# A change to a kernel

A Trainium2 kernel in Tile for eight cores. Each change is traced through the code before it is run; then its result is given, and at the end why.

## The reference

~~~python
import numpy as np
import jax
import jax.numpy as jnp
def _softmax(x, axis=-1):
    return jax.nn.softmax(x, axis=axis)
def _gelu(x):
    return jax.nn.gelu(x, approximate=True)
def _silu(x):
    return jax.nn.silu(x)
def _sigmoid(x):
    return jax.nn.sigmoid(x)
def _layernorm(x, axis=-1, eps=1e-05):
    m = jnp.mean(x, axis=axis, keepdims=True)
    v = jnp.var(x, axis=axis, keepdims=True)
    return (x - m) / jnp.sqrt(v + eps)
def _scatter_add(tgt, idx, src, axis=0):
    return tgt.at[idx].add(src)
def _segment_sum(src, seg, n):
    return jax.ops.segment_sum(src, seg, n)
kernel_name = 'mk_macaron_d1_jaxref_r8_c54fbb'
def setup_float32(seed: int=0):
    np.random.seed(seed)
    _w = jnp.asarray
    def _L0_attn_setup():
        import jax, jax.numpy as jnp
        import numpy as np
        key = jax.random.key(0)
        ks = jax.random.split(key, 5)
        B, T, D = (4, 512, 128)
        x = jax.random.normal(ks[0], (B, T, D), dtype=jnp.float32)
        Wqkv = jax.random.normal(ks[1], (D, 3 * D), dtype=jnp.float32) * D ** (-0.5)
        bqkv = jax.random.normal(ks[2], (3 * D,), dtype=jnp.float32) * 0.02
        Wout = jax.random.normal(ks[3], (D, D), dtype=jnp.float32) * D ** (-0.5)
        bout = jax.random.normal(ks[4], (D,), dtype=jnp.float32) * 0.02
        return {'x': x, 'Wqkv': Wqkv, 'bqkv': bqkv, 'Wout': Wout, 'bout': bout}
    _L0_attn_in = _L0_attn_setup()
    def _L0_ffn_setup():
        import jax, jax.numpy as jnp
        import numpy as np
        N_EMBD = 128
        NUM_EXPERTS = 8
        TOP_K = 2
        D_FF = 4 * N_EMBD
        B, S = (4, 256)
        key = jax.random.key(0)
        ks = jax.random.split(key, 7)
        scale = lambda fan_in: 1.0 / np.sqrt(fan_in)
        x = jax.random.normal(ks[0], (B, S, N_EMBD), dtype=jnp.float32)
        W_router = jax.random.normal(ks[1], (N_EMBD, NUM_EXPERTS), dtype=jnp.float32) * scale(N_EMBD)
        b_router = jnp.zeros((NUM_EXPERTS,), dtype=jnp.float32)
        W1 = jax.random.normal(ks[2], (NUM_EXPERTS, N_EMBD, D_FF), dtype=jnp.float32) * scale(N_EMBD)
        b1 = jnp.zeros((NUM_EXPERTS, D_FF), dtype=jnp.float32)
        W2 = jax.random.normal(ks[3], (NUM_EXPERTS, D_FF, N_EMBD), dtype=jnp.float32) * scale(D_FF)
        b2 = jnpp = jnp.zeros((NUM_EXPERTS, N_EMBD), dtype=jnp.float32)
        return {'x': x, 'W_router': W_router, 'b_router': b_router, 'W1': W1, 'b1': b1, 'W2': W2, 'b2': b2}
    _L0_ffn_in = _L0_ffn_setup()
    _d = {'L0_attn_x': _L0_attn_in['x'], 'L0_attn_Wqkv': _L0_attn_in['Wqkv'], 'L0_attn_bqkv': _L0_attn_in['bqkv'], 'L0_attn_Wout': _L0_attn_in['Wout'], 'L0_attn_bout': _L0_attn_in['bout'], 'L0_ffn_W_router': _L0_ffn_in['W_router'], 'L0_ffn_b_router': _L0_ffn_in['b_router'], 'L0_ffn_W1': _L0_ffn_in['W1'], 'L0_ffn_b1': _L0_ffn_in['b1'], 'L0_ffn_W2': _L0_ffn_in['W2'], 'L0_ffn_b2': _L0_ffn_in['b2']}
    _x0 = _d['L0_attn_x']
    _d['L0_attn_x'] = jax.random.normal(jax.random.fold_in(jax.random.key(0), 1), (4, 512, 128), dtype=_x0.dtype)
    del _x0
    return _d
def reference_float32(L0_attn_x, L0_attn_Wqkv, L0_attn_bqkv, L0_attn_Wout, L0_attn_bout, L0_ffn_W_router, L0_ffn_b_router, L0_ffn_W1, L0_ffn_b1, L0_ffn_W2, L0_ffn_b2):
    def _L0_attn_ref(x, Wqkv, bqkv, Wout, bout):
        import jax, jax.numpy as jnp
        import numpy as np
        qkv = jnp.einsum('btd,de->bte', x, Wqkv) + bqkv
        q, k, v = jnp.split(qkv, 3, axis=-1)
        q = q / jnp.linalg.norm(q, axis=-1, keepdims=True)
        k = k / jnp.linalg.norm(k, axis=-1, keepdims=True)
        kv = jnp.sum(k * v, axis=-2, keepdims=True)
        out = q * kv
        return jnp.einsum('btd,de->bte', out, Wout) + bout
    def _L0_ffn_ref(x, W_router, b_router, W1, b1, W2, b2):
        import jax, jax.numpy as jnp
        import numpy as np
        N_EMBD = 128
        NUM_EXPERTS = 8
        TOP_K = 2
        D_FF = 4 * N_EMBD
        B, S = (4, 256)
        Bv, Sv, D = x.shape
        flat_x = x.reshape(-1, D)
        T = flat_x.shape[0]
        logits = flat_x @ W_router + b_router
        top_vals, top_idx = jax.lax.top_k(logits, TOP_K)
        neg_inf = jnp.full_like(logits, -jnp.inf)
        sparse_logits = neg_inf.at[jnp.arange(T)[:, None], top_idx].set(top_vals)
        router_weights = jax.nn.softmax(sparse_logits, axis=-1)
        final_output = jnp.zeros_like(flat_x)
        for e in range(NUM_EXPERTS):
            expert_mask = jnp.any(top_idx == e, axis=-1)
            h = jax.nn.relu(flat_x @ W1[e] + b1[e])
            y = h @ W2[e] + b2[e]
            w = router_weights[:, e] * expert_mask.astype(x.dtype)
            final_output = final_output + y * w[:, None]
        return final_output.reshape(Bv, Sv, D)
    x = L0_attn_x
    x = x + 0.5 * _L0_ffn_ref(_layernorm(x, axis=-1), L0_ffn_W_router, L0_ffn_b_router, L0_ffn_W1, L0_ffn_b1, L0_ffn_W2, L0_ffn_b2)
    x = x + _L0_attn_ref(_layernorm(x, axis=-1), L0_attn_Wqkv, L0_attn_bqkv, L0_attn_Wout, L0_attn_bout)
    x = x + 0.5 * _L0_ffn_ref(_layernorm(x, axis=-1), L0_ffn_W_router, L0_ffn_b_router, L0_ffn_W1, L0_ffn_b1, L0_ffn_W2, L0_ffn_b2)
    return x
_drawn_inputs = setup_float32
def setup_float32(seed=0):
    import zlib
    import numpy as np
    out = dict(_drawn_inputs(seed))
    spreads = {'L0_ffn_b_router': (0.0, 0.1), 'L0_ffn_b1': (0.0, 0.1), 'L0_ffn_b2': (0.0, 0.1)}
    factors = {'L0_attn_bqkv': 2.812}
    for name, (base, spread) in spreads.items():
        noise = np.random.default_rng([zlib.crc32(name.encode()), seed]).standard_normal(out[name].shape)
        drawn = base * np.exp(spread * noise) if base else spread * noise
        out[name] = jnp.asarray(drawn.astype(out[name].dtype))
    for name, factor in factors.items():
        out[name] = (out[name] * factor).astype(out[name].dtype)
    return out
def setup_inputs():
    return {k: jnp.asarray(v).astype(jnp.bfloat16) for k, v in setup_float32(0).items()}
def reference(**inputs):
    out = reference_float32(**{k: v.astype(jnp.float32) for k, v in inputs.items()})
    return jax.tree.map(lambda v: v.astype(jnp.bfloat16), out)
~~~

## The kernel

This version passes the check below.

~~~python
from concourse import mybir, bass
from concourse.libnrt import PhysicalAddress, get_dma_mask_from_physical, logical_to_physical_core_id
from concourse.masks import make_identity
BF = mybir.dt.bfloat16
F32 = mybir.dt.float32
ET = mybir.EngineType
POOL = ET.Pool
SP = ET.SP
A = mybir.ActivationFunctionType
ALU = mybir.AluOpType
AX = mybir.AxisListType
ALL = [list(range(8))]
E, D, FF, C = 8, 128, 512, 4
RESERVE = {"H": 3, "Y": 2, "S": 1, "T": 1, "U": 1, "O": 1, "B": 1, "F": 1}
BIAS = (4000, 0)
PEN = (0, 0)
OFF = {}
DELTA = {}
FORCE = {}
SEED, NOISE, LOOK = 1, 0, 250
ORDER = (
    "5D 15P 16P 0D 6D 17D 53P 7A 9D 55P 14A 8A 54D 12A 10P 13G 57P 56A 11D 1P 59P 29D 58A 3D 2D 39P 40P 30D 4D 31A 60D 61P 41A 36A 18P 38A 74P 32A 37G 33D "
    "62A 63P 19D 42P 65P 75D 64A 71P 34P 67P 66A 20D 35D 86P 21D 72D 76P 22A 77P 87A 136P 23D 43D 73P 24D 78A 44D 80P 25D 26G 45D 68A 83P 97D 79P 98D 84A "
    "88P 137D 89P 81A 27P 85P 99D 154P 46A 102D 82P 90A 101D 139P 47D 28D 155A 92P 48D 100D 104P 50G 151P 93D 140A 91P 49D 138P 94A 103D 51P 148P 152A 105D "
    "69P 52D 95P 106D 149A 96P 162D 169P 142P 107D 70A 141P 170D 131G 143A 108P 111D 150P 112D 163D 109A 145P 115G 113A 110P 166D 114A 144P 146A 116D 156P "
    "164D 118A 147P 117D 157P 168D 120A 153P 119D 121A 165D 158A 122P 159A 123D 160P 167D 124G 161P 125D 171D 126A 129P 132D 130A 195G 172P 133D 127A 175D "
    "128A 134P 173A 176D 135D 177A 179G 174P 200D 178A 210P 201D 180D 202A 204D 211A 189D 203A 182A 212P 181D 205P 209A 193P 207A 206D 190A 213D 208G 194D "
    "223P 184A 214D 183D 191A 244P 215D 185A 192A 224D 216A 186P 241P 245A 229P 187D 242A 217D 225P 188G 218D 238P 219D 230A 220G 243P 196D 249D 247P 246A "
    "226P 197D 239A 221P 255D 198P 235P 222D 227A 199D 231P 240P 260D 236A 270P 261D 254D 256P 262A 248P 264D 232P 271A 251D 263A 269A 272P 267A 265P 233A "
    "237P 268G 273D 266D 228P 274D 295P 275D 253D 301P 276A 234P 296A 277D 257D 292P 302A 278D 297P 279D 280G 250D 286P 293A 313D 303P 252D 287A 281P 294P "
    "315D 283P 282D 312D 288P 284A 289P 310D 316P 298P 290A 285P 317D 304P 258D 299A 291P 309D 259G 305A 300P 311D 306A 307P 314D 308P 318D 319G "
)
BB2 = 0
STEP, ZT = 390, 3
NACC = (2, 1, 1, 1)
LN2 = 0.6931471805599453
def input_shard_spec():
    return {"L0_attn_x": ("core_a", ("core_b", "hbm"), None)}
def peer(arm, r):
    lg = arm.logical
    ph = logical_to_physical_core_id(lg - lg % 8 + r, arm.node_id_4, trn_type="TRN2")
    pa = PhysicalAddress.from_phys(ph)
    return pa.pnc, pa.rid, get_dma_mask_from_physical(arm.pa.phys, ph)
def quarters(m):
    bits = [i for i in range(16) if m >> i & 1]
    k = len(bits) // 4
    return [sum(1 << i for i in bits[j * k:(j + 1) * k]) for j in range(4)]
LAT = {
    "P": {"P": 0, "A": 197, "D": 197, "G": 300},
    "A": {"P": 187, "A": 150, "D": 152, "G": 160},
    "D": {"P": 181, "A": 128, "D": 127, "G": 155},
    "G": {"P": 190, "A": 150, "D": 160, "G": 96},
}
WARM_AT, THROTTLE_AT = 4990, 8400
def pe_time(cols, t):
    if t < WARM_AT:
        return cols * 0.833
    if t < THROTTLE_AT:
        return cols * 0.4167 + 2.5 * max(1, cols // 128)
    return cols * 0.516
class Plan:
    def __init__(self, pools):
        self.ops = []
        self.pools = pools
        self.users = {}
        self.base = 0
        self.tag = ''
        self.accs = {}
        self.acc = {}
    def op(self, engs, fn, deps=(), rel=0, alloc=None, use=(), extra=0, bias=0, chain=None, tail=0):
        i = len(self.ops)
        deps = [d for d in deps if d is not None]
        self.ops.append(dict(tag=self.tag, engs=engs, fn=fn, deps=deps, rel=rel, alloc=alloc, use=list(use), extra=extra, chain=chain, tail=tail, bias=bias + self.base + OFF.get(self.tag, 0)))
        for k in use:
            self.users.setdefault(k, []).append(i)
        return i
    def replay(self):
        ops = self.ops
        free = {e: 0.0 for e in "PADG"}
        done, eng, slot, start, kend = {}, {}, {}, {}, {}
        slots = {p: [(0.0, None)] * k for p, k in self.pools.items()}
        left = {k: len(v) for k, v in self.users.items()}
        accs = {c: [None] * k for c, k in self.accs.items()}
        order = []
        for w in ORDER.split():
            i, e = int(w[:-1]), w[-1]
            o = ops[i]
            t = max([o["rel"], free[e]] + [done[d] + LAT[eng[d]][e] + ops[d]["extra"] + (79 if e == "D" and o["use"] and eng[d] == "D" else 0) for d in o["deps"]])
            if o["chain"]:
                v = accs[o["chain"]]
                j = min(range(len(v)), key=lambda j: -1 if v[j] is None else done[v[j]])
                self.acc[i] = (j, v[j] is None)
                t = max(t, 0 if v[j] is None else done[v[j]] + 206)
                v[j] = i
            if o["alloc"]:
                p, k = o["alloc"]
                st, si = min((s[0], j) for j, s in enumerate(slots[p]) if s[1] is None)
                t = max(t, st)
                slots[p][si] = (0.0, k)
                slot[k] = (p, si)
            d = o["engs"][e]
            d = d[0] if isinstance(d, tuple) else d
            start[i], eng[i] = t, e
            done[i] = free[e] = t + (pe_time(d, t) if e == "P" else d)
            for k in o["use"]:
                left[k] -= 1
                kend[k] = max(kend.get(k, 0), done[i])
                if left[k] == 0:
                    p, j = slot[k]
                    slots[p][j] = (kend[k] + 187, None)
            order.append(i)
        assert len(order) == len(ops)
        order.sort(key=lambda i: (start[i], done[i]))
        return order, start, done, eng, slot
    def run(self):
        ops = self.ops
        n = len(ops)
        succ = [[] for _ in range(n)]
        for i, o in enumerate(ops):
            for d in o["deps"]:
                succ[d].append(i)
        def dur(i, e, t):
            v = ops[i]["engs"][e]
            v = v[0] if isinstance(v, tuple) else v
            return pe_time(v, t) if e == "P" else v
        def pen(i, e):
            v = ops[i]["engs"][e]
            return v[1] if isinstance(v, tuple) else 0
        bl = [0.0] * n
        for i in reversed(range(n)):
            o = ops[i]
            best = min(dur(i, e, 1e9) for e in o["engs"])
            tail = 0
            for s in succ[i]:
                lat = min(LAT[e][f] for e in o["engs"] for f in ops[s]["engs"])
                tail = max(tail, lat + bl[s])
            bl[i] = best + o["extra"] + tail + o["tail"]
        bl = [b + o["bias"] for b, o in zip(bl, ops)]
        z = SEED
        for i in range(n):
            bl[i] += DELTA.get(i, 0)
            z = (z * 1103515245 + 12345) & 0x7fffffff
            bl[i] += NOISE * (z / 0x7fffffff - 0.5)
        free = {e: 0.0 for e in "PADG"}
        done, eng, slot, start = {}, {}, {}, {}
        slots = {p: [(0.0, None)] * k for p, k in self.pools.items()}
        left = {k: len(v) for k, v in self.users.items()}
        accs = {c: [None] * k for c, k in self.accs.items()}
        kend = {}
        need = [len(o["deps"]) for o in ops]
        ready = [i for i in range(n) if not need[i]]
        rtime = {}
        order = []
        while ready:
            cand = []
            for i in ready:
                o = ops[i]
                si, st = None, 0.0
                if o["alloc"]:
                    p = o["alloc"][0]
                    fr = [(s[0], j) for j, s in enumerate(slots[p]) if s[1] is None]
                    if len(fr) < RESERVE[o["alloc"][1][0]]:
                        continue
                    st, si = min(fr)
                engs = (FORCE[i],) if i in FORCE and FORCE[i] in o["engs"] else o["engs"]
                for e in engs:
                    r = rtime.get((i, e))
                    if r is None:
                        r = max([o["rel"]] + [done[d] + LAT[eng[d]][e] + ops[d]["extra"] + (79 if e == "D" and o["use"] and eng[d] == "D" else 0) for d in o["deps"]])
                        rtime[i, e] = r
                    t = max(r, st, free[e])
                    if o["chain"]:
                        t = max(t, min(-1 if d is None else done[d] + 206 for d in accs[o["chain"]]))
                    cand.append((t, t + dur(i, e, t), i, e, si))
            assert cand, "no operation can run"
            best = {}
            for c in cand:
                if c[2] not in best or c[1] + pen(c[2], c[3]) < best[c[2]][1] + pen(c[2], best[c[2]][3]):
                    best[c[2]] = c
            picks = []
            for e in "PADG":
                ce = [c for c in best.values() if c[3] == e]
                if not ce:
                    continue
                m = min(c[0] for c in ce)
                top = max((c for c in ce if c[0] <= m + LOOK), key=lambda c: (bl[c[2]], -c[2]))
                fill = [c for c in ce if c[1] <= top[0] + 30 and c[2] != top[2]]
                if top[0] > m and fill:
                    top = max(fill, key=lambda c: (bl[c[2]], -c[2]))
                picks.append(top)
            t, f, i, e, si = min(picks, key=lambda c: (c[0], -bl[c[2]]))
            o = ops[i]
            ready.remove(i)
            for j in succ[i]:
                need[j] -= 1
                if not need[j]:
                    ready.append(j)
            start[i], done[i], eng[i], free[e] = t, f, e, f
            if o["chain"]:
                v = accs[o["chain"]]
                j = min(range(len(v)), key=lambda j: -1 if v[j] is None else done[v[j]])
                self.acc[i] = (j, v[j] is None)
                v[j] = i
            if o["alloc"]:
                p, k = o["alloc"]
                slots[p][si] = (0.0, k)
                slot[k] = (p, si)
            for k in o["use"]:
                left[k] -= 1
                kend[k] = max(kend.get(k, 0), f)
                if left[k] == 0:
                    p, j = slot[k]
                    slots[p][j] = (kend[k] + 187, None)
            order.append(i)
        assert len(order) == n
        order.sort(key=lambda i: (start[i], done[i]))
        return order, start, done, eng, slot
def kernel(tc, ins, outs):
    nc = tc.nc
    x = ins["L0_attn_x"]
    out = outs[0]
    with (
        tc.sbuf_pool(name="cst", bufs=1) as cst,
        tc.psum_pool(name="ps", bufs=1) as psp,
    ):
        cnt = [0]
        def sb(shape, dt, name):
            cnt[0] += 1
            return cst.tile(shape, dt, name=f"{name}_{cnt[0]}")
        xa = sb([128, 2, D], BF, "xa")
        xb = [xa[:, t, :] for t in range(2)]
        w1 = sb([128, E, FF], BF, "w1")
        w1p = sb([128, E, FF], BF, "w1p")
        w2 = sb([128, E, C * D], BF, "w2")
        wr = sb([128, E], BF, "wr")
        wrh = sb([128, E], BF, "wrh")
        wrl = sb([128, E], BF, "wrl")
        wrf = sb([128, E], F32, "wrf")
        brb = sb([128, E], BF, "brb")
        b2r = sb([E, D], BF, "b2r")
        boutb = sb([128, D], BF, "boutb")
        wqkv = sb([128, 3 * D], BF, "wqkv")
        wqc = sb([128, 3 * D], BF, "wqc")
        bqb = sb([128, 3 * D], BF, "bqb")
        wout = sb([128, D], BF, "wout")
        nc.scalar.preload_act_table_set("natural_log_exp_and_others")
        nc.sync.dma_start(out=xa[:, 0, :], in_=x[0].rearrange("(p i) d -> i p d", i=4))
        for lo, hi in ((0, 1), (1, 2), (2, 3), (3, 4), (4, 5), (5, 6), (6, 7), (7, 8)):
            nc.sync.dma_start(out=w1[:, lo:hi, :], in_=ins["L0_ffn_W1"][lo:hi].rearrange("e d f -> d e f"))
            if lo == 3:
                nc.sync.dma_start(out=xa[:, 1, :], in_=x[1].rearrange("(p i) d -> i p d", i=4))
        for lo, hi in ((0, 1), (1, 2), (2, 4), (4, 6), (6, 7), (7, 8)):
            nc.sync.dma_start(out=w2[:, lo:hi, :], in_=ins["L0_ffn_W2"][lo:hi].rearrange("e (p c) d -> p e (c d)", c=C))
        nc.sync.dma_start(out=wqkv[:], in_=ins["L0_attn_Wqkv"][:, :])
        nc.sync.dma_start(out=bqb[:], in_=ins["L0_attn_bqkv"][:].unsqueeze(0).to_broadcast([128, 3 * D]))
        nc.sync.dma_start(out=wout[:], in_=ins["L0_attn_Wout"][:, :])
        nc.sync.dma_start(out=boutb[:], in_=ins["L0_attn_bout"][:].unsqueeze(0).to_broadcast([128, D]))
        ident = sb([128, 128], BF, "ident")
        idf = sb([128, 128], F32, "idf")
        msub = sb([128, 128], BF, "msub")
        cen = sb([128, 128], BF, "cen")
        warm = sb([128, 512], BF, "warm")
        eps = sb([128, 2], F32, "eps")
        kva = [sb([128, 4], F32, "kva") for t in range(2)]
        gat = [sb([128, 2, 4, D], BF, "gat") for t in range(2)]
        yo = [sb([128, D], BF, "yo") for t in range(2)]
        plan = Plan({"G": 7})
        op = plan.op
        where = {}
        tiles = {}
        scratch = psp.tile([128, 512], F32, name="scratch", offset=7 * 2048)
        def ps(k):
            if k not in tiles:
                bf = k[0] == "T"
                tiles[k] = psp.tile([128, 1024 if bf else 512], BF if bf else F32, name=f"ps{k}", offset=2048 * where[k][1])
            return tiles[k][:, 0:128] if k[0] in "TYOBF" else tiles[k][:]
        def evac(e, dst, src):
            if e == "A":
                nc.scalar.copy(dst, src)
            else:
                nc.vector.tensor_copy(dst, src)
        def mm(o, l, r, start=True, stop=True):
            nc.tensor.matmul(o, l, r, start=start, stop=stop)
        T_W1 = [2805, 3217, 3614, 4034, 4875, 5297, 5694, 6114]
        T_X = [2250, 4311]
        T_B1, T_BR = 4900, 5750
        T_W2 = [6522, 6919, 7713, 7713, 8507, 8507, 8904, 9301]
        T_QKV, T_WR, T_SM = 9614, 4200, 6200
        folded = [None] * E
        keyc = [0]
        def key(p):
            keyc[0] += 1
            return f"{p}{keyc[0]}"
        def fold(e):
            k = key("H")
            m = op({"P": 512}, lambda _: mm(ps(k), msub[:], w1[:, e, :]), rel=T_W1[e], alloc=("G", k))
            folded[e] = op({"A": 478, "D": 598}, lambda g: evac(g, w1p[0:127, e, :], ps(k)[0:127, :]), [m], use=[k])
        def fold_router():
            k = key("S")
            ce = op({"D": 102}, lambda _: nc.vector.tensor_scalar(cen[:], ident[:], -1.0 / 128, None, op0=ALU.add), rel=2600)
            m = op({"P": 8}, lambda _: mm(ps(k)[:, 0:E], cen[:], wr[:]), [ce], rel=T_WR, alloc=("G", k))
            a = op({"D": 73}, lambda _: nc.vector.tensor_copy(wrf[:], ps(k)[:, 0:E]), [m], use=[k])
            b = op({"D": 73}, lambda _: nc.vector.tensor_copy(wrh[:], ps(k)[:, 0:E]), [m], use=[k])
            c = op({"D": 77}, lambda _: nc.vector.tensor_tensor(wrl[:], ps(k)[:, 0:E], wrh[:], op=ALU.subtract), [b], use=[k])
            return a, c, ce
        def fold_qkv():
            k = key("H")
            m = op({"P": 384}, lambda _: mm(ps(k)[:, 0:384], cen[:], wqkv[:]), [wr_ready[2]], rel=T_QKV, alloc=("G", k))
            return op({"A": 371, "D": 465}, lambda g: evac(g, wqc[:], ps(k)[:, 0:384]), [m], use=[k])
        def transposed(src, dep, name, engs={"A": 158, "D": 131}, f32=False, odt=BF):
            k = key("F" if f32 else "T")
            dst = sb([128, D], odt, name)
            m = op({"P": 512 if f32 else 128}, lambda _: nc.tensor.transpose(ps(k), src, (idf if f32 else ident)[:]), dep, alloc=("G", k))
            return dst, op(engs, lambda g: evac(g, dst[:], ps(k)), [m], use=[k])
        def head(xin, dep, rel=0, f32=False):
            s = {}
            st = sb([128, 6], F32, "st")
            mv = sb([128, 2], F32, "mv")
            sc = sb([128, 4], F32, "sc")
            fb = sb([128, D], BF, "fb")
            a = op({"D": 202}, lambda _: nc.vector.bn_stats(st[:], xin), dep, rel=rel)
            b = op({"D": 75}, lambda _: nc.vector.bn_aggr(mv[:], st[:]), [a])
            c = op({"A": 188}, lambda _: nc.scalar.activation(sc[:, 0:1], mv[:, 1:2], A.Ln, bias=eps[:, 0:1]), [b])
            d = op({"A": 94}, lambda _: nc.scalar.activation(fb[:, 127:128], sc[:, 0:1], A.Exp, scale=0.5), [c])
            f = op({"D": 190}, lambda _: nc.vector.tensor_scalar(fb[:, 0:127], xin[:, 0:127], mv[:, 0:1], None, op0=ALU.subtract), [b])
            s["fT"], s["fTi"] = transposed(fb[:], [d, f], "fT")
            h = op({"A": 94}, lambda _: nc.scalar.activation(sc[:, 2:3], sc[:, 0:1], A.Exp, scale=-0.5), [c])
            h2 = op({"G": 175}, lambda _: nc.gpsimd.tensor_scalar(sc[:, 3:4], sc[:, 2:3], 0.5, None, op0=ALU.mult), [h])
            g = op({"A": 94}, lambda _: nc.scalar.activation(sc[:, 1:2], sc[:, 0:1], A.Exp, scale=0.5), [c])
            if f32:
                rT, rTi = transposed(xin, dep, "rT", {"A": 158, "D": 198}, True, F32)
            else:
                r0 = op({"P": 1}, lambda _: None, dep, rel=rel)
                rT, rTi = transposed(xin, [r0], "rT")
            k = key("S")
            def logits(_):
                q = ps(k)[:, 0:E]
                if f32:
                    mm(q, rT[:], wrf[:])
                else:
                    mm(q, rT[:], wrh[:], True, False)
                    mm(q, rT[:], wrl[:], False, True)
            lg = op({"P": 120}, logits, [rTi, *wr_ready[:2]], alloc=("G", k))
            lt = sb([128, E], F32, "lt")
            top = sb([128, 8], F32, "top")
            nv = sb([128, 1], F32, "nv")
            ex = sb([128, E], F32, "ex")
            mk = sb([128, E], F32, "mk")
            sm = sb([128, 1], F32, "sm")
            w = sb([128, E], F32, "w")
            wb = sb([128, E], BF, "wb")
            q0 = op({"D": 138}, lambda _: nc.vector.scalar_tensor_tensor(lt[:], brb[:], sc[:, 1:2], ps(k)[:, 0:E], op0=ALU.mult, op1=ALU.add), [lg, g], rel=T_BR, use=[k])
            q1 = op({"D": 73}, lambda _: nc.vector.max(out=top[:], in_=lt[:]), [q0])
            q2 = op({"D": 130}, lambda _: nc.vector.tensor_scalar(nv[:], top[:, 0:1], sc[:, 2:3], -1.0, op0=ALU.mult, op1=ALU.mult), [q1, h])
            q3 = op({"A": 287}, lambda _: nc.scalar.activation(ex[:], lt[:], A.Exp, bias=nv[:], scale=sc[:, 2:3]), [q2])
            q4 = op({"D": 138}, lambda _: nc.vector.scalar_tensor_tensor(mk[:], lt[:], top[:, 1:2], ex[:], op0=ALU.is_ge, op1=ALU.mult, accum_out=sm[:]), [q3])
            q4 = op({"D": 75}, lambda _: nc.vector.reciprocal(sm[:], sm[:]), [q4])
            q5 = op({"D": 194}, lambda _: nc.vector.tensor_scalar(w[:], mk[:], sm[:], sc[:, 3:4], op0=ALU.mult, op1=ALU.mult), [q4, h2])
            q6 = op({"G": 280}, lambda _: nc.gpsimd.tensor_scalar(wb[:], mk[:], sm[:], 0.5, op0=ALU.mult, op1=ALU.mult), [q4], bias=BB2)
            k2 = key("T")
            wt = sb([E, D], BF, "wt")
            q7 = op({"P": 128}, lambda _: nc.tensor.transpose(ps(k2)[0:E, :], wb[:], ident[:]), [q6], alloc=("G", k2), bias=BB2)
            q8 = op({"A": 158, "D": 131}, lambda g: evac(g, wt[:], ps(k2)[0:E, :]), [q7], use=[k2], bias=BB2)
            s.update(w=w, wi=q5, wt=wt, wti=q8)
            return s
        def moe(s, xin, xdep, yo_, dpen, name, nacc):
            fT, fTi = s["fT"], s["fTi"]
            acc = sb([128, D], F32, "acc")
            accs = [acc] + [sb([128, D], F32, "odd") for _ in range(nacc - 1)]
            plan.accs[name] = nacc
            ops_c = []
            for e in range(E):
                kh, ky = key("H"), key("Y")
                h = sb([128, C, 128], BF, "h")
                wv = w1p[:, e, :].rearrange("d (p c) -> d c p", c=C)
                def up(_, kh=kh, wv=wv):
                    for c in range(C):
                        mm(ps(kh)[:, c * 128:(c + 1) * 128], wv[:, c, :], fT[:])
                def relu(g, kh=kh, h=h):
                    hv = h[:].rearrange("p c t -> p (c t)")
                    if g == "A":
                        nc.scalar.activation(hv, ps(kh), A.Relu)
                    else:
                        nc.vector.tensor_scalar(hv, ps(kh), 0.0, None, op0=ALU.max)
                def down(_, ky=ky, h=h, e=e):
                    for c in range(C):
                        mm(ps(ky), h[:, c, :], w2[:, e, c * D:(c + 1) * D], c == 0, c == C - 1)
                a = op({"P": 512}, up, [fTi, folded[e]], rel=T_B1, alloc=("G", kh))
                if e < E - 1:
                    b = op({"A": 478, "D": (598, dpen)}, relu, [a], use=[kh])
                    c_ = op({"P": 512}, down, [b], rel=T_W2[e], alloc=("G", ky))
                else:
                    def half(g, i, kh=kh, h=h):
                        hv = h[:, 2 * i:2 * i + 2, :].rearrange("p c t -> p (c t)")
                        if g == "A":
                            nc.scalar.activation(hv, ps(kh)[:, 256 * i:256 * i + 256], A.Relu)
                        else:
                            nc.vector.tensor_scalar(hv, ps(kh)[:, 256 * i:256 * i + 256], 0.0, None, op0=ALU.max)
                    def dhalf(i, ky=ky, h=h, e=e):
                        for c in (2 * i, 2 * i + 1):
                            mm(ps(ky), h[:, c, :], w2[:, e, c * D:(c + 1) * D], c == 0, c == C - 1)
                    b0 = op({"A": 265, "D": 331}, lambda g: half(g, 0), [a], use=[kh])
                    b1_ = op({"A": 265, "D": 331}, lambda g: half(g, 1), [a], use=[kh])
                    c0 = op({"P": 256}, lambda _: dhalf(0), [b0], rel=T_W2[e], alloc=("G", ky))
                    c_ = op({"P": 256}, lambda _: dhalf(1), [b1_, c0])
                ops_c.append((e, c_, ky))
            members = []
            def comb(i, e, ky):
                wv_ = s["w"][:, e:e + 1]
                j, first = plan.acc[i]
                if first and j:
                    nc.vector.tensor_scalar(accs[j][:], ps(ky), wv_, None, op0=ALU.mult)
                else:
                    nc.vector.scalar_tensor_tensor(accs[j][:], ps(ky), wv_, xin if first else accs[j][:], op0=ALU.mult, op1=ALU.add)
            def bias2(i, kb):
                j, first = plan.acc[i]
                if first and j:
                    nc.vector.tensor_copy(accs[j][:], ps(kb))
                else:
                    nc.vector.tensor_tensor(accs[j][:], ps(kb), xin if first else accs[j][:], op=ALU.add)
            for e, c_, ky in ops_c[:-1]:
                i = len(plan.ops)
                members.append(op({"D": 263}, lambda _, i=i, e=e, ky=ky: comb(i, e, ky), [c_, s["wi"], xdep], use=[ky], chain=name, tail=(7 - e) * STEP))
            kb = key("B")
            bm = op({"P": 128}, lambda _: mm(ps(kb), s["wt"][:], b2r[:]), [s["wti"]], rel=T_SM, alloc=("G", kb))
            i = len(plan.ops)
            members.append(op({"D": 202}, lambda _, i=i: bias2(i, kb), [bm, xdep], use=[kb], chain=name, tail=ZT * STEP))
            if nacc == 2:
                members = [op({"D": 202}, lambda _: nc.vector.tensor_tensor(acc[:], accs[1][:], acc[:], op=ALU.add), members)]
            e, c_, ky = ops_c[-1]
            dst = yo_[:] if yo_ is not None else acc[:]
            fin = op({"D": 263}, lambda _: nc.vector.scalar_tensor_tensor(dst, ps(ky), s["w"][:, e:e + 1], acc[:], op0=ALU.mult, op1=ALU.add), [c_] + members, use=[ky])
            return acc, fin
        def attn(cc, t, acc, fin):
            xT, xTi = transposed(acc[:], [fin], "xT", {"A": 158, "D": 198}, True)
            ku = key("U")
            m = op({"P": 384}, lambda _: mm(ps(ku)[:, 0:384], xT[:], wqc[:]), [xTi, qkv_ready], alloc=("G", ku))
            bs = sb([128, 6], F32, "bs")
            mv = sb([128, 2], F32, "mva")
            sc = sb([128, 4], F32, "sca")
            ss = sb([128, 2], F32, "ss")
            rr = sb([128, 2], F32, "rr")
            rkb = sb([128, 1], BF, "rkb")
            kb = sb([128, D], BF, "kb")
            vb = sb([128, D], BF, "vb")
            qb = sb([128, D], BF, "qb")
            jk = sb([128, D], BF, "jk")
            jq = sb([128, D], BF, "jq")
            P = sb([128, D], BF, "P")
            x1o = sb([128, D], F32, "x1o")
            a = op({"D": 202}, lambda _: nc.vector.bn_stats(bs[:], acc[:]), [fin])
            b = op({"D": 75}, lambda _: nc.vector.bn_aggr(mv[:], bs[:]), [a])
            c = op({"A": 188}, lambda _: nc.scalar.activation(sc[:, 0:1], mv[:, 1:2], A.Ln, bias=eps[:, 0:1]), [b])
            s_ = op({"A": 94}, lambda _: nc.scalar.activation(sc[:, 1:2], sc[:, 0:1], A.Exp, scale=0.5), [c])
            ve = op({"G": 175}, lambda _: nc.gpsimd.tensor_scalar(sc[:, 3:4], mv[:, 1:2], 1e-5, None, op0=ALU.add), [b])
            def affine(dst, j):
                return lambda _: nc.vector.scalar_tensor_tensor(dst[:], bqb[:, j * D:(j + 1) * D], sc[:, 1:2], ps(ku)[:, j * D:(j + 1) * D], op0=ALU.mult, op1=ALU.add)
            k_ = op({"D": 263}, affine(kb, 1), [m, s_], use=[ku])
            v_ = op({"D": 263}, affine(vb, 2), [m, s_], use=[ku])
            sq = op({"A": 293}, lambda _: nc.scalar.activation(jk[:], kb[:], A.Square, accum_out=ss[:, 0:1]), [k_])
            p_ = op({"D": 135}, lambda _: nc.vector.tensor_tensor(P[:], kb[:], vb[:], op=ALU.mult), [k_, v_])
            l_ = op({"A": 188}, lambda _: nc.scalar.activation(rr[:, 0:1], ss[:, 0:1], A.Ln, scale=sc[:, 3:4]), [sq, ve])
            r_ = op({"A": 94}, lambda _: nc.scalar.activation(rkb[:], rr[:, 0:1], A.Exp, scale=-0.5), [l_])
            kk = key("S")
            kv = op({"P": 60}, lambda _: mm(ps(kk)[:, 0:1], P[:], rkb[:]), [p_, r_], alloc=("G", kk))
            cp = op({"D": 65}, lambda _: nc.vector.tensor_copy(kva[t][:, 0:1], ps(kk)[:, 0:1]), [kv], use=[kk])
            xc = op({"G": 400}, lambda _: exchange(cc, t), [cp], extra=90)
            q_ = op({"D": 263}, affine(qb, 0), [m, s_], use=[ku])
            qs = op({"A": 293}, lambda _: nc.scalar.activation(jq[:], qb[:], A.Square, accum_out=ss[:, 1:2]), [q_])
            ql = op({"A": 94}, lambda _: nc.scalar.activation(rr[:, 1:2], ss[:, 1:2], A.Ln), [qs])
            qe = op({"A": 94}, lambda _: nc.scalar.activation(rr[:, 1:2], rr[:, 1:2], A.Exp, scale=-0.5), [ql])
            qT, qTi = transposed(qb[:], [q_], "qT")
            xo = op({"G": 381}, lambda _: nc.gpsimd.tensor_tensor(x1o[:], acc[:], boutb[:], op=ALU.add), [fin])
            kvs = sb([128, 1], F32, "kvs")
            wos = sb([128, D], BF, "wos")
            x2 = sb([128, D], F32, "x2")
            g1 = op({"D": 73}, lambda _: nc.vector.tensor_reduce(kvs[:], kva[t][:], axis=AX.X, op=ALU.add), [xc])
            g2 = op({"D": 163}, lambda _: nc.vector.tensor_scalar(wos[:], wout[:], kvs[:], None, op0=ALU.mult), [g1])
            ko = key("O")
            g3 = op({"P": 128}, lambda _: mm(ps(ko), qT[:], wos[:]), [g2, qTi], alloc=("G", ko))
            g4 = op({"D": 263}, lambda _: nc.vector.scalar_tensor_tensor(x2[:], ps(ko), rr[:, 1:2], x1o[:], op0=ALU.mult, op1=ALU.add), [g3, qe, xo], use=[ko])
            return x2, g4
        def exchange(cc, t):
            for arm in tc.SwitchCoreId([POOL], n=512):
                r = arm.logical % 8
                trs = []
                taken = 0
                for j in range(3):
                    dst = r - r % 4 + (r % 4 + j + 1) % 4
                    pid, rid, m = peer(arm, dst)
                    free = [i for i in range(16) if (m & ~taken) >> i & 1][:4]
                    mask = sum(1 << i for i in free)
                    taken |= mask
                    trs.append(bass.RemoteDMATransfer(
                        srcs=[bass.Src(kva[t][:, 0:1])],
                        dsts=[bass.Dst(kva[t][:, j + 1:j + 2], rid=rid, pnc=pid, write_sem=cc.sems[t].sem)],
                        dma_engine_mask=mask))
                cc.remote_dma_fused(trs)
            cc.wait_inc(cc.sems[t], 12, acquire=[kva[t][:, 1:4]])
        def send_out(cc, t):
            for arm in tc.SwitchCoreId([POOL, SP], n=512):
                r = arm.logical % 8
                pid, rid, m = peer(arm, 0)
                q, g = r % 4, r // 4
                cc.remote_dma_fused([
                    bass.RemoteDMATransfer(
                        srcs=[bass.Src(yo[t][32 * i:32 * i + 32, :])],
                        dsts=[bass.Dst(gat[t][32 * q:32 * q + 32, g, i, :], rid=rid, pnc=pid, write_sem=cc.sems[2 + t].sem)],
                        dma_engine_mask=mk)
                    for i, mk in enumerate(quarters(m))])
                if r == 0:
                    cc.wait_inc(cc.sems[2 + t], 4 * 16 + 4 * 8, acquire=[gat[t][:]])
                    for g in range(2):
                        nc.sync.dma_start(
                            out=out[2 * g + t].rearrange("(p i) d -> p (i d)", i=4),
                            in_=gat[t][:, g].rearrange("p i d -> p (i d)"))
        with tc.collective(replica_groups=ALL, shared_outs=[kva[0][:, 1:4], kva[1][:, 1:4], gat[0][:], gat[1][:]], sems=4) as cc:
            plan.base = BIAS[0]
            wr_ready = fold_router()
            s1 = []
            for t in range(2):
                plan.base = BIAS[t]
                plan.tag = f"h1{t}"
                s1.append(head(xb[t], [], rel=T_X[t]))
            plan.base = BIAS[0]
            plan.tag = "fold"
            for e in range(E):
                fold(e)
            qkv_ready = fold_qkv()
            x2 = []
            for t in range(2):
                plan.base = BIAS[t]
                plan.tag = f"m1{t}"
                acc, fin = moe(s1[t], xb[t], None, None, PEN[0], f"m1{t}", NACC[t])
                plan.tag = f"at{t}"
                x2.append(attn(cc, t, acc, fin))
            for t in range(2):
                plan.base = BIAS[t]
                plan.tag = f"h2{t}"
                s2 = head(x2[t][0][:], [x2[t][1]], f32=True)
                plan.tag = f"m2{t}"
                _, fin = moe(s2, x2[t][0][:], x2[t][1], yo[t], PEN[1], f"m2{t}", NACC[2 + t])
                op({"G": 300}, lambda _, t=t: send_out(cc, t), [fin], extra=5000)
            order, start, done, eng, slot = plan.replay() if ORDER else plan.run()
            where.update(slot)
            print("PLAN end", max(done.values()), "busy", {e: round(sum(done[i] - start[i] for i in order if eng[i] == e)) for e in "PADG"})
            for i in order:
                print("PLANROW", eng[i], round(start[i]), round(done[i] - start[i]))
            pe = [i for i in order if eng[i] == "P"]
            gap = {}
            prev = 450.0
            for i in pe:
                room = start[i] - prev
                if prev < WARM_AT:
                    gap[i] = int(room / 107)
                elif room > 150:
                    gap[i] = int((room - 60) * 0.9 / pe_time(128, prev))
                prev = max(done[i], prev)
            with tc.manual_schedule(engines={ET.PE, ET.Activation, ET.DVE, ET.Pool, ET.SP}):
                make_identity(nc, ident[:])
                nc.gpsimd.affine_select(out=msub[:], in_=ident[:], compare_op=ALU.not_equal, fill=-1.0, base=-127,
                                        pattern=[[0, 128]], channel_multiplier=1)
                nc.gpsimd.dma_start(out=wr[:], in_=ins["L0_ffn_W_router"][:, :])
                nc.gpsimd.dma_start(out=w1p[127:128, :, :], in_=ins["L0_ffn_b1"][:, :].unsqueeze(0))
                nc.gpsimd.dma_start(out=brb[:], in_=ins["L0_ffn_b_router"][:].unsqueeze(0).to_broadcast([128, E]))
                nc.gpsimd.dma_start(out=b2r[:], in_=ins["L0_ffn_b2"][:, :])
                nc.gpsimd.tensor_copy(idf[:], ident[:])
                nc.vector.memset(warm[:], 0.0)
                nc.vector.memset(eps[:, 0:1], 1e-5)
                nc.vector.memset(eps[:, 1:2], -LN2)
                for i in order:
                    for _ in range(gap.get(i, 0)):
                        mm(scratch[:, 0:128], warm[:, 0:128], warm[:, 0:128])
                    plan.ops[i]["fn"](eng[i])
~~~

## The check

Each version is built for the chip and then run in the instruction-level simulator with its race detector on. The run must end, and the outputs must be finite and agree with the reference within bounds. A version can fail by a data race, a semaphore race, a deadlock, NaN or inf, wrong values, a read of memory that it has not written, or a refusal by the build. The simulator fills memory that was never written with NaN and refuses most reads of bytes that still belong to an earlier tile. Tile gives a tile its slot at its first write; tiles of one tag take their slots in the order in which the code first writes them, while other ready work may be reordered; a deadlock over slots is found when the kernel is built. The race detector takes semaphore waits and drains, with what follows from them, as order. Queue order serves between TensorE's matmuls and transposes, except in the row-tile case below; on another engine it does not order a compute instruction's write after an earlier compute instruction's read, whatever the distance. It also counts as data races, when nothing orders them, two engines on one PSUM bank and 32-partition quadrant, reads included; two matmuls from different row tiles of one tiling mode into one bank and quadrant; and two Pool instructions in which different Q7 cores both read or both write the same 16 partitions, the cores being counted from each operand's start partition. A wait on an engine's compute instruction covers its earlier compute instructions. Most reads of SBUF or PSUM bytes last written under another tensor's name are refused, padding included.

## Change 1, to the kernel above

~~~diff
--- before.py
+++ after.py
@@ -237,7 +237,7 @@
         wrl = sb([128, E], BF, "wrl")
         wrf = sb([128, E], F32, "wrf")
         brb = sb([128, E], BF, "brb")
-        b2r = sb([E, D], BF, "b2r")
+        b2r = sb([128, D], BF, "b2r")
         boutb = sb([128, D], BF, "boutb")
         wqkv = sb([128, 3 * D], BF, "wqkv")
         wqc = sb([128, 3 * D], BF, "wqc")
@@ -261,6 +261,8 @@
         cen = sb([128, 128], BF, "cen")
         warm = sb([128, 512], BF, "warm")
         eps = sb([128, 2], F32, "eps")
+        wbs = sb([128, 4, 128], BF, "wbs")
+        wts = []
         kva = [sb([128, 4], F32, "kva") for t in range(2)]
         gat = [sb([128, 2, 4, D], BF, "gat") for t in range(2)]
         yo = [sb([128, D], BF, "yo") for t in range(2)]
@@ -310,7 +312,7 @@
         def transposed(src, dep, name, engs={"A": 158, "D": 131}, f32=False, odt=BF):
             k = key("F" if f32 else "T")
             dst = sb([128, D], odt, name)
-            m = op({"P": 512 if f32 else 128}, lambda _: nc.tensor.transpose(ps(k), src, (idf if f32 else ident)[:]), dep, alloc=("G", k))
+            m = op({"P": 256 if f32 else 128}, lambda _: nc.tensor.transpose(ps(k), src, (idf if f32 else ident)[:]), dep, alloc=("G", k))
             return dst, op(engs, lambda g: evac(g, dst[:], ps(k)), [m], use=[k])
         def head(xin, dep, rel=0, f32=False):
             s = {}
@@ -348,7 +350,7 @@
             mk = sb([128, E], F32, "mk")
             sm = sb([128, 1], F32, "sm")
             w = sb([128, E], F32, "w")
-            wb = sb([128, E], BF, "wb")
+            wb = wbs[:, len(wts), :]
             q0 = op({"D": 138}, lambda _: nc.vector.scalar_tensor_tensor(lt[:], brb[:], sc[:, 1:2], ps(k)[:, 0:E], op0=ALU.mult, op1=ALU.add), [lg, g], rel=T_BR, use=[k])
             q1 = op({"D": 73}, lambda _: nc.vector.max(out=top[:], in_=lt[:]), [q0])
             q2 = op({"D": 130}, lambda _: nc.vector.tensor_scalar(nv[:], top[:, 0:1], sc[:, 2:3], -1.0, op0=ALU.mult, op1=ALU.mult), [q1, h])
@@ -356,11 +358,12 @@
             q4 = op({"D": 138}, lambda _: nc.vector.scalar_tensor_tensor(mk[:], lt[:], top[:, 1:2], ex[:], op0=ALU.is_ge, op1=ALU.mult, accum_out=sm[:]), [q3])
             q4 = op({"D": 75}, lambda _: nc.vector.reciprocal(sm[:], sm[:]), [q4])
             q5 = op({"D": 194}, lambda _: nc.vector.tensor_scalar(w[:], mk[:], sm[:], sc[:, 3:4], op0=ALU.mult, op1=ALU.mult), [q4, h2])
-            q6 = op({"G": 280}, lambda _: nc.gpsimd.tensor_scalar(wb[:], mk[:], sm[:], 0.5, op0=ALU.mult, op1=ALU.mult), [q4], bias=BB2)
+            q6 = op({"G": 280}, lambda _: nc.gpsimd.tensor_scalar(wb[:, 0:E], mk[:], sm[:], 0.5, op0=ALU.mult, op1=ALU.mult), [q4], bias=BB2)
             k2 = key("T")
-            wt = sb([E, D], BF, "wt")
-            q7 = op({"P": 128}, lambda _: nc.tensor.transpose(ps(k2)[0:E, :], wb[:], ident[:]), [q6], alloc=("G", k2), bias=BB2)
-            q8 = op({"A": 158, "D": 131}, lambda g: evac(g, wt[:], ps(k2)[0:E, :]), [q7], use=[k2], bias=BB2)
+            wt = sb([128, D], BF, "wt")
+            wts.append(wt)
+            q7 = op({"P": 128}, lambda _: nc.tensor.transpose(ps(k2), wb, ident[:]), [q6], alloc=("G", k2), bias=BB2)
+            q8 = op({"A": 158, "D": 131}, lambda g: evac(g, wt[:], ps(k2)), [q7], use=[k2], bias=BB2)
             s.update(w=w, wi=q5, wt=wt, wti=q8)
             return s
         def moe(s, xin, xdep, yo_, dpen, name, nacc):
@@ -557,13 +560,15 @@
                     gap[i] = int((room - 60) * 0.9 / pe_time(128, prev))
                 prev = max(done[i], prev)
             with tc.manual_schedule(engines={ET.PE, ET.Activation, ET.DVE, ET.Pool, ET.SP}):
+                nc.vector.memset(b2r[:], 0.0)
+                nc.vector.memset(wbs[:], 0.0)
                 make_identity(nc, ident[:])
                 nc.gpsimd.affine_select(out=msub[:], in_=ident[:], compare_op=ALU.not_equal, fill=-1.0, base=-127,
                                         pattern=[[0, 128]], channel_multiplier=1)
                 nc.gpsimd.dma_start(out=wr[:], in_=ins["L0_ffn_W_router"][:, :])
                 nc.gpsimd.dma_start(out=w1p[127:128, :, :], in_=ins["L0_ffn_b1"][:, :].unsqueeze(0))
                 nc.gpsimd.dma_start(out=brb[:], in_=ins["L0_ffn_b_router"][:].unsqueeze(0).to_broadcast([128, E]))
-                nc.gpsimd.dma_start(out=b2r[:], in_=ins["L0_ffn_b2"][:, :])
+                nc.gpsimd.dma_start(out=b2r[0:E, :], in_=ins["L0_ffn_b2"][:, :])
                 nc.gpsimd.tensor_copy(idf[:], ident[:])
                 nc.vector.memset(warm[:], 0.0)
                 nc.vector.memset(eps[:, 0:1], 1e-5)
~~~

### Trace

**Step 1, the hunks in order.**
- `b2r` grows from `[E, D]` to `[128, D]`, SBUF bf16.
- New tile `wbs` `[128, 4, 128]` bf16, and a Python list `wts`.
- In `transposed`, the modelled PE cost of an f32 transpose falls from 512 to 256. The emitted instruction is the same.
- `wb` becomes `wbs[:, len(wts), :]`, a view of `[128, 128]`.
- `q6` writes `wb[:, 0:E]`; `wt` becomes `[128, D]`; `q7` transposes the whole view into `ps(k2)`; `q8` copies all of `ps(k2)`.
- Two DVE memsets, of `b2r` and `wbs`, come first in the manual schedule; the `b2r` DMA now targets `b2r[0:E, :]`.
- No semaphore changes.

**Step 2, index of `wbs`.** Does each head get its own slice? `head` is called for t = 0 and 1 in the `h1` loop, then for t = 0 and 1 in the `h2` loop. `wb = wbs[:, len(wts), :]` is evaluated while the plan is built, and `wts.append(wt)` comes later in the same call. The values are therefore 0, 1, 2 and 3, within a dimension of 4. The lambdas of `q6` and `q7` close over locals of that one call, so a later call cannot rebind them. The view has shape `[128, 128]`, as `xa[:, t, :]` has, and slicing such a view again is the form `xin[:, 0:127]`.

**Step 3, who writes the bytes that `q7` reads.** The transpose reads columns 0..127 of the slice on 128 partitions. Columns 0..7 come from `q6` on Pool; columns 8..127 come only from `nc.vector.memset(wbs[:], 0.0)`. That memset covers all four slices and is emitted before the loop over `order`, hence before any `q6` or `q7`. It goes under the same tile name. Two accesses need order: the Pool write after the DVE memset (same bytes 0..15 of the slice), and the PE read after both. Tile tracks RAW and WAW through its access history and puts in the semaphores, and the program order is memset, `q6`, `q7`. No uninitialised column is left to carry NaN into the product.

**Step 4, `b2r`.** The memset writes 128 rows, then `nc.gpsimd.dma_start(out=b2r[0:E, :], ...)` writes rows 0..7. Could the zeroes land after the DMA? The memset is emitted first and the two overlap on rows 0..7, so the DMA's issue on Pool carries a wait on DVE. The memset has nothing in front of it on DVE, so that wait ends. Rows 8..127 stay zero. The source `[8, 128]` matches the destination `[8, 128]`.

**Step 5, the arithmetic.** `q7` gives `wb.T`: rows 0..7 hold the half weights for 128 tokens, rows 8..127 hold zero. `ps(k2)` for a key beginning with T is columns 0..127 of a `[128, 1024]` bf16 tile, so the output is `[128, 128]` in the input's dtype, as the PSUM page of the Trainium skill asks of a transpose. That page's warning concerns 2-byte slots written in pairs: with unit step, an even run of 128 and an aligned bank start, each element lands at its own address. `q8` then reads just what was written and fills all of `wt`. The bias matmul `mm(ps(kb), s["wt"][:], b2r[:])` contracts over 128 rows on both sides; rows 8..127 add 0 times 0. The result equals the eight-row product.

**Step 6, PSUM quadrants and row tiles.** The transpose and its copy now touch four quadrants instead of one. Does another tenant of the bank use quadrants 1 to 3 at that time? One slot is one bank, and `where[k][1]` gives slots 0 to 6, with `scratch` in bank 7 used by PE alone. A bank belongs to one key until its last `use`, so no second tenant lives in the upper quadrants. The bias matmul moves from K = 8 to K = 128, which is the full row span, so it makes no new row-tile pair.

**Step 7, the plan under the new cost.** The ORDER string names 320 operations by index. Has the count or any index moved? `q6`, `q7` and `q8` are still one `op` each, with the same engines, and nothing was added, so indices 0..319 keep their meaning. The cost 256 alters `done`, and so `start`, slots and the number of filler matmuls.

Occupancy in `replay` goes by ORDER and by `left`, not by time, so `min` over free slots is never empty where it was not before. For a reuse, `t = max(t, st)` with `st` equal to `kend + 187`, so the new tenant starts after the last reader in the sorted list. For a dependency, `t` is at least `done[d]` plus a positive latency, or on PE to PE at least `done[d]` with a positive duration. On each engine, `free[e]` keeps starts rising.

The sort by `(start, done)` is thus a valid order of dependencies, and every wait points backward in it. No cycle over engine queues can come from that.

**Step 8, accumulators.** With `NACC` equal to (2, 1, 1, 1), only `m10` has two. A chain member starts no sooner than `done[v[j]] + 206`, and `first` is true for the first on each accumulator. With eight members both accumulators get a first use: `j = 0` seeds from `xin`, `j = 1` is written outright. A different split changes only the order of fp32 additions. `fin` still depends on all members or on their sum.

**Step 9, filler matmuls.** A negative room gives `range` of a negative number, hence none. More of them write only `scratch` and read `warm`, whose memset comes ahead of the loop.

**Step 10, Pool and exchange.** `q6` starts at partition 0 for every operand, as the other Pool arithmetic does, so a core keeps to its own 16 partitions. All operands of `q6` are SBUF. The shift of `kva` and `gat` by `wbs` is the same on all eight cores, as one program is built. The expected counts 12 and 96 and their writers are not touched.

**Step 11, legality and space.** The memsets are DVE writes to SBUF in bf16. `b2r` and `wt` keep 256 bytes per partition; `wbs` takes 1024 bytes in place of four small tiles. Growth is under 1 KiB, so a sum is not needed.

**Step 12, weighing.** No fault was found. The riskiest new access is the transpose's read of columns 8..127 of `wbs`, closed by `nc.vector.memset(wbs[:], 0.0)` ahead of the loop. Next is the shifted replay, closed by `t = max(t, st)` and the sort by start. The forecast is a pass, with small remaining doubt over the re-timed schedule.

Verdict before the run: it passes the check (chance of passing: 93 in 100).

### Result

The version passed the check.

## Why change 1 passed

A near version gave wrong values:

~~~text
AssertionError: relative error 7.049259e-02 > 2e-2
assert 0.07049259459013242 < 0.02
~~~

From that version to this one:

~~~diff
--- before.py
+++ after.py
@@ -561,4 +561,6 @@
                 prev = max(done[i], prev)
             with tc.manual_schedule(engines={ET.PE, ET.Activation, ET.DVE, ET.Pool, ET.SP}):
+                nc.vector.memset(b2r[:], 0.0)
+                nc.vector.memset(wbs[:], 0.0)
                 make_identity(nc, ident[:])
                 nc.gpsimd.affine_select(out=msub[:], in_=ident[:], compare_op=ALU.not_equal, fill=-1.0, base=-127,
@@ -570,6 +572,4 @@
                 nc.gpsimd.tensor_copy(idf[:], ident[:])
                 nc.vector.memset(warm[:], 0.0)
-                nc.vector.memset(b2r[:], 0.0)
-                nc.vector.memset(wbs[:], 0.0)
                 nc.vector.memset(eps[:, 0:1], 1e-5)
                 nc.vector.memset(eps[:, 1:2], -LN2)
~~~

The place most easily broken is `b2r`. Two writers share its rows 0 to 7: `nc.vector.memset(b2r[:], 0.0)`, which covers all 128 rows, and the DMA `nc.gpsimd.dma_start(out=b2r[0:E, :], ...)`. Tile orders overlapping writes in the order in which the code writes them, so the later one decides the contents. Here the memset is the first line of the manual schedule. The DMA lands over it, and rows 8 to 127 stay zero.

In the near version the same memset stood after `nc.gpsimd.tensor_copy(idf[:], ident[:])`, hence after the DMA. The write was still ordered, so there was no race, and it replaced b2 by zeros. The bias matmul `mm(ps(kb), s["wt"][:], b2r[:])` then added nothing. The inputs give `L0_ffn_b2` a spread of 0.1, and the run reported "relative error 7.049259e-02 > 2e-2", finite and wrong.

The memset of `wbs` moved as well, but in both versions it precedes the loop holding `q6` and `q7`, so the `b2r` line alone explains the message. That the order of the two writes decides comes from the code with Tile's tracking of overlapping writes. The zeroed columns of `wbs` and rows of `b2r` make the wider product equal the eight-row one.

On a chip. No chip run of this version is shown, and a pass in the simulator leaves that open.

The trace in hindsight. The forecast was right. Step 4 decided it: it asked "Could the zeroes land after the DMA?" and closed the question with the emission order and the overlap on rows 0..7. The near run shows the opposite order giving wrong values. Step 12 ranked the unwritten columns of `wbs` and the shifted replay above the `b2r` order, while the near run failed at `b2r`. The recounts hold: slices 0 to 3, operations 0 to 319, eight chain members, counts 12 and 96, and 1024 bytes for `wbs`. The pass settles, for the simulator, the doubt about the re-timed plan after 512 became 256.

To carry over. When an operand is padded with a whole-tile memset and a DMA fills part of it, check that the memset is written before the DMA: ordered the other way there is no race, and the data become zeros.
